# A change to a kernel

A Trainium2 kernel in raw Bass. Each change is traced through the code before it is run; then its result is given, and at the end why.

## The inputs

From the reference program:

~~~python
kernel_name = 'mk_seq_preln_d1_jaxref_r4_0ed402'
~~~

The reference program's inputs, by name, type and shape:

~~~text
L0_attn_x: float32 [4, 1024, 256]
L0_attn_Wq: float32 [256, 256]
L0_attn_bq: float32 [256]
L0_attn_Wk: float32 [256, 256]
L0_attn_bk: float32 [256]
L0_attn_Wv: float32 [256, 256]
L0_attn_bv: float32 [256]
L0_attn_Wo: float32 [256, 256]
L0_attn_bo: float32 [256]
L0_ffn_norm_weight: float32 [256]
L0_ffn_gate_weight: bfloat16 [8, 256]
L0_ffn_gate_bias: bfloat16 [8]
L0_ffn_mlp1_weight: bfloat16 [8, 512, 256]
L0_ffn_mlp1_bias: bfloat16 [8, 512]
L0_ffn_mlp2_weight: bfloat16 [8, 256, 256]
L0_ffn_mlp2_bias: bfloat16 [8, 256]
~~~

## The kernel

This version passes the check below. Parts that the changes do not touch are left out, as marked.

~~~python
from contextlib import ExitStack
import concourse.bass as bass
from concourse import mybir
FP32 = mybir.dt.float32
FP32R = mybir.dt.float32r
BF16 = mybir.dt.bfloat16
INT32 = mybir.dt.int32
ALU = mybir.AluOpType
ACT = mybir.ActivationFunctionType
AX_X = mybir.AxisListType.X
P = 128
B, L, E = 4, 1024, 256
H, HD = 16, 16
NE, TOPK, FI = 8, 2, 256
LIMIT, ALPHA, EPS = 7.0, 1.702, 1e-5
CT = E // P
TT = L // P
HG = 4
NG = H // HG
KT = L // P
STEPS = NG * KT
C = 512
NCH = L // C
TC = C // P
NF = 2 * NE
SROWS = 6 * HD
MROWS = 2
VW = HD + 1
SCALE = HD ** -0.5
SAFE_SCORE = 60.0
Q_PARTS = (0, 0, 0, 1, 1, 2)
K_PARTS = (0, 1, 2, 0, 1, 0)
def looped(value):
    return not isinstance(value, int)
def block_kernel(nc, x, wqk, bqk, wv, bv, wo, bo, nw, gate, gate_b, w1, b1, w2, b2, rope, ident_in, heads_in, rank_in,
                 out, safe_score=SAFE_SCORE):
    PREP = {}
    POST = {}
    EXPERTS = {}
    def place(table, step, half, *stages):
        table.setdefault((step, half), []).extend(stages)
    place(PREP, 0, 0, ("x_in", 0))
    place(PREP, 1, 0, ("stats1", 0))
    place(PREP, 1, 1, ("rstd1", 0))
    place(PREP, 2, 1, ("xn", 0))
    place(PREP, 3, 1, ("xT", 0))
    place(PREP, 4, 0, ("xT", 1))
    for a, t in enumerate((5, 8, 11, 15)):
        place(PREP, t, 0, ("qk", a))
        place(PREP, t, 1, ("rope", a))
        place(PREP, t + 2, 0, ("part1", a))
        place(PREP, t + 2, 1, ("length", a))
        place(PREP, t + 3, 0, ("part2", a))
        place(PREP, t + 3, 1, ("part3", a))
    place(PREP, 18, 0, ("v", 0))
    place(PREP, 21, 0, ("v", 1))
    place(PREP, 19, 1, ("guard", 0))
    place(POST, 0, 1, ("x1_in", 0))
    place(POST, 2, 0, ("x1_b", 0))
    place(POST, 6, 0, ("wo", 0))
    place(POST, 7, 0, ("wo", 1))
    place(POST, 8, 0, ("stats2", 0))
    place(POST, 8, 1, ("rstd2", 0))
    place(POST, 9, 1, ("xc", 0))
    place(POST, 10, 0, ("ss", 0))
    place(POST, 10, 1, ("ms", 0))
    place(POST, 11, 0, ("rrms", 0))
    place(POST, 11, 1, ("nf", 0))
    place(POST, 12, 0, ("nfT", 0))
    place(POST, 12, 1, ("logits", 0))
    place(POST, 13, 0, ("gates1", 0))
    place(POST, 13, 1, ("etop", 0))
    place(POST, 14, 0, ("gates2", 0))
    place(POST, 16, 0, ("combT", 0))
    place(POST, 16, 1, ("b2", 0))
    place(POST, 17, 0, ("b2", 1))
    FFN0, LAG = 13, 4
    for f in range(NF + LAG):
        step = FFN0 + f * 3 // 2
        if f >= LAG:
            place(EXPERTS, step, 0, ("down", f - LAG))
        if 1 <= f <= NF:
            place(EXPERTS, step, 0, ("tanh", f - 1))
            place(EXPERTS, step, 1, ("hidden", f - 1))
        if f < NF:
            place(EXPERTS, step, 1, ("up", f))
    FINAL = step
    place(EXPERTS, FINAL, 1, ("final", 0))
    FILLS = ("xT", "qk", "v", "length", "wo", "nfT", "logits", "combT", "b2")
    PREP_FILLS = sum(st in FILLS for l in PREP.values() for st, _ in l)
    POST_FILLS = sum(st in FILLS for l in POST.values() for st, _ in l)
    class Beside:
        def at(self, base, b, n, prep, post):
            self.n, self.last = base, None
            if looped(base) or base:
                for step in range(STEPS):
                    for half in range(2):
                        for _ in self.stages(b, n, step, half, prep, post, False):
                            pass
                self.n = base
        def stages(self, b, n, step, place, prep, post, late):
            todo = []
            after, before, before2 = (b + 1, n), ((b, n - 1) if n else (b - 1, NCH - 1)), (b - 1, n)
            if late:
                todo += [(st, a, before2) for st, a in EXPERTS.get((step + STEPS, place), [])]
            if prep:
                todo += [(st, a, after) for st, a in PREP.get((step, place), [])]
            if post:
                todo += [(st, a, before) for st, a in POST.get((step, place), [])]
                todo += [(st, a, before) for st, a in EXPERTS.get((step, place), [])]
            for st, a, (batch, chunk) in todo:
                k = (self.n, self.last)
                if st in FILLS:
                    self.n, self.last = self.n + 1, (st, a, NCH * batch + chunk)
                yield st, a, batch, chunk, k
    ctx = ExitStack()
    with ctx:
        def sb(name, shape, dt):
            return ctx.enter_context(nc.sbuf_tensor(name, shape, dt))
        def ps(name, shape, dt):
            return ctx.enter_context(nc.psum_tensor(name, shape, dt))
        def sem(name):
            return ctx.enter_context(nc.semaphore(name))
        def scratch(name, shape, dt):
            return nc.dram_tensor(name, shape, dt, kind="Internal").ap()
        qk_scr = scratch("qk_scr", (B, 2, 3, E, L), BF16)
        m_scr = scratch("m_scr", (B, MROWS, H, L), BF16)
        o_scr = scratch("o_scr", (B * NCH, NG, P, C), FP32)
        rec_scr = scratch("rec_scr", (B * NCH, NG, HG, C), FP32)
        wqk_sb = sb("wqk_sb", [P, CT, 2 * E], FP32)
        bqk_sb = sb("bqk_sb", [P, 4], FP32)
        wv_sb = sb("wv_sb", [P, CT, E], FP32)
        bv_sb = sb("bv_sb", [P, E], FP32)
# ... lines 134 to 150 left out
        X = sb("X", [P, TC, E], FP32)
        xn = sb("xn", [P, TC, E], FP32)
        xnT = sb("xnT", [P, CT, C], FP32)
        qb = sb("qb", [P, 2, C], FP32)
# ... lines 155 to 159 left out
        V = sb("V", [P, KT, H, VW], FP32)
# ... lines 161 to 163 left out
        O = sb("O", [P, 2, C], FP32)
# ... lines 165 to 170 left out
        X1s = sb("X1s", [P, 2, TC, E], FP32)
        xc = sb("xc", [P, 2, TC, E], BF16)
        nf = sb("nf", [P, TC, E], BF16)
        x2b = sb("x2b", [P, TC, E], BF16)
        nfT = sb("nfT", [P, CT, C], BF16)
        acc = sb("acc", [P, TC, E], FP32)
        combT = sb("combT", [NE, C], FP32)
        W1 = sb("W1", [P, 2, CT, 2 * FI], BF16)
        W2b = sb("W2b", [P, 2, CT * E], BF16)
# ... lines 180 to 187 left out
        mv1, mv2 = sb("mv1", [P, TC, 2], FP32), sb("mv2", [P, TC, 2], FP32)
        var1, rstd1, var2, rstd2, ss, ms, rrms, top1, top2, pickm, dtop, etop, w_1, w_2 = (
            sb(n, [P, TC], FP32) for n in ("var1", "rstd1", "var2", "rstd2", "ss", "ms", "rrms", "top1", "top2",
                                           "pickm", "dtop", "etop", "w_1", "w_2"))
        sqs = sb("sqs", [P, E], FP32)
        nsq = sb("nsq", [P, 2, 4], FP32)
# ... lines 194 to 200 left out
        S = ps("S", [P, 2, 2 * C], FP32)
        OP = ps("OP", [P, C], FP32)
        A = ps("A", [P, C], FP32)
        BB = ps("BB", [P, C], FP32)
        D = ps("D", [P, C], FP32)
        c_ld, c_set, passed = sem("c_ld"), sem("c_set"), sem("passed")
        d_full = sem("d_full")
# ... lines 208 to 211 left out
        scr_w = [sem("scr_w0"), sem("scr_w1")]
        nrm_red, nsq_s, nsqa_s, bound_s, flag_s = (sem(n) for n in ("nrm_red", "nsq_s", "nsqa_s", "bound_s", "flag_s"))
        vn_s, v_s = sem("vn_s"), sem("v_s")
        ex_ld = [sem("ex_ld0"), sem("ex_ld1")]
# ... lines 216 to 218 left out
        o_ev, o_w, o_r, sum_r, rec_s, rec_w, rec_r, on_s = (
            sem(n) for n in ("o_ev", "o_w", "o_r", "sum_r", "rec_s", "rec_w", "rec_r", "on_s"))
        x1_ld, x1_b, x1_s, stat2, aggr2, var2_s, rstd2_s, xc_s, ss_s, ms_s, rrms_s, nf_s, nfT_s = (
            sem(n) for n in ("x1_ld", "x1_b", "x1_s", "stat2", "aggr2", "var2_s", "rstd2_s", "xc_s", "ss_s", "ms_s",
                             "rrms_s", "nf_s", "nfT_s"))
        gating, dtop_s, etop_s, comb_s, combT_s, acc_s = (
# ... lines 225 to 229 left out
        N_LOADS = 16
        N_CONST_SET = 10
        STACK = 16 * (2 * len(Q_PARTS) + 1)
        EX_STACK = 16 * 2 * len(Q_PARTS)
        GATES1, GATING = 13, 18
        PAIRS = 2 * STEPS
        x_v = x.rearrange("b (n t p) c -> (b n) p t c", p=P, t=TC)
        out_v = out.rearrange("b (n t p) c -> (b n) p t c", p=P, t=TC)
        def wait_apart(engine, *waits):
            for signal, value in waits:
                engine.wait_ge(signal, value)
                engine.sem_inc(passed, 1)
        FILLED0 = NCH * PREP_FILLS
        FILLED1 = FILLED0 + NCH * PREP_FILLS + POST_FILLS
        LOOP_FILLS = NCH * (PREP_FILLS + POST_FILLS)
        FILLED3 = FILLED1 + 2 * LOOP_FILLS
        FILLED4 = FILLED3 + NCH * POST_FILLS
        def run(engine, beside, stage, attend, start, turn):
            beside.at(0, 0, 0, False, False)
            for n in range(NCH):
                for step in range(STEPS):
                    for place in range(2):
                        for now in beside.stages(-1, n, step, place, True, False, False):
                            stage(*now)
            start()
            turn(0)
            def body(b, prep, base):
                beside.at(base, b - 1, NCH - 1, True, looped(b) or b >= 1)
                for n in range(NCH):
                    w = NCH * b + n
                    for s in range(STEPS):
                        def aside(place):
                            for now in beside.stages(b, n, s, place, prep, looped(b) or w >= 1, looped(b) or w >= 2):
                                stage(*now)
                        attend(b, n, s, prep, aside)
                if prep:
                    turn(b + 1)
# ... lines 267 to 270 left out
            beside.at(FILLED4, B - 1, NCH - 1, False, True)
            for step in range(FINAL + 1):
                for place in range(2):
                    attend(B, 0, step, False, None, place)
                    left = (B, 0, step, place, False, True, True) if step < STEPS else (B, 1, step - STEPS, place, False, False, True)
                    for now in beside.stages(*left):
                        stage(*now)
        block = ctx.enter_context(nc.Block())
        @block.sync
        def _(sp):
            loads = (
                (wqk_sb[:, :, :], wqk.rearrange("(c p) n -> p c n", p=P)), (bqk_sb[:, :], bqk),
                (wv_sb[:, :, :], wv.rearrange("(c p) n -> p c n", p=P)), (bv_sb[:, :], bv[None, :].to_broadcast([P, E])),
                (wo_sb[:, :, :], wo.rearrange("(c p) n -> p c n", p=P)), (bo_sb[:, :], bo[None, :].to_broadcast([P, E])),
                (nw_sb[:, :], nw[None, :].to_broadcast([P, E])),
                (gate_sb[:, :, :], gate.rearrange("(c p) n -> p c n", p=P)),
                (gate_b_sb[:, :], gate_b[None, :].to_broadcast([P, NE])),
                (b1_sb[:, :, :, :], b1), (b2_sb[:, :], b2), (cos_sb[:, :], rope[0]), (sin_sb[:, :], rope[1]),
                (ident[:, :], ident_in), (rank[:, :], rank_in[None, :].to_broadcast([P, NE])), (same_head_f[:, :], heads_in),
            )
            assert len(loads) == N_LOADS
            def stack(b, n, g, signal, shifts):
                for blk, (qp, kp) in enumerate(zip(Q_PARTS, K_PARTS)):
                    rows, ch = slice(HD * blk, HD * (blk + 1)), slice(HG * HD * g, HG * HD * (g + 1))
                    sp.dma_start(Qs[rows, g % 2, :, :],
                                 qk_scr[b, 0, qp, ch, C * n:C * (n + 1)].rearrange("(j d) t -> d j t", d=HD)).then_inc(signal, 16)
                    sp.dma_start(Ks[rows, g % 2, :, :],
                                 qk_scr[b, 1, kp, ch, :].rearrange("(j d) t -> d j t", d=HD)).then_inc(signal, 16)
                if shifts:
                    sp.dma_start(Qs[SROWS:SROWS + MROWS, g % 2, :, :],
                                 m_scr[b, :, HG * g:HG * (g + 1), C * n:C * (n + 1)]).then_inc(signal, 16)
            def flag_of(b):
                return sp.value_load(exact_flag[0:1, bass.ds(b, 1)], min_val=0, max_val=1)
            def stage(st, a, bb, n, filling):
                k = filling[0]
                u = NCH * bb + n
                if st == "x_in":
                    if looped(u) or u >= 1:
                        sp.wait_ge(xn_s, TC * u)
                    sp.dma_start(X[:, :, :], x_v[bass.ds(u, 1)].rearrange("o p t c -> (o p) t c")).then_inc(x_ld, 16)
                elif st == "part3":
                    sp.wait_ge(qk_p3, 4 * u + a + 1)
                    sp.dma_start(qk_scr[bb, a // 2, :, P * (a % 2):P * (a % 2 + 1), C * n:C * (n + 1)]
                                 .rearrange("a p t -> p a t"), parts[:, a % 2, :, :]).then_inc(scr_w[a % 2], 16)
                elif st == "x1_in":
                    if looped(bb) or bb:
                        sp.wait_ge(acc_s, 2 * u)
                    sp.dma_start(X1s[:, n, :, :], x_v[bass.ds(u, 1)].rearrange("o p t c -> (o p) t c")).then_inc(x1_ld, 16)
                elif st == "up":
                    e, it = divmod(a, 2)
                    if it == 1 and e + 2 < NE:
                        wait_apart(sp, (m1_mm, 4 * NE * u + 4 * (e + 1)), (w2_s, NE * u + e + 1))
                        load_expert(e + 2)
                    if a == NF - 1:
                        wait_apart(sp, (m1_mm, 4 * NE * (u + 1)), (w2_s, NE * (u + 1)))
                        load_expert(0)
                        load_expert(1)
                elif st == "final":
                    sp.wait_ge(x2_s, 2 * (u + 1))
                    sp.dma_start(out_v[bass.ds(u, 1)].rearrange("o p t c -> (o p) t c"), acc[:, :, :]).then_inc(out_w, 16)
            def load_expert(e):
                sp.dma_start(W1[:, e % 2, :, :], w1[e]).then_inc(w1_ld[e % 2], 16)
                sp.dma_start(W2b[:, e % 2, :], w2[e]).then_inc(w2_ld[e % 2], 16)
            def output_way(b, n, g, kt, place):
                u = NCH * b + n
                G = NG * u + g
# ... lines 337 to 339 left out
                if (kt, place) == (1, 1):
                    wait_apart(sp, (o_w, 16 * (G + 1)))
                    for j in range(HG):
                        r = 32 * j + HD
                        sp.dma_start(sums_c[32 * j:32 * (j + 1), :],
                                     o_scr[bass.ds(u, 1), g, r:r + 1, :].rearrange("o h (j t) -> (o h j) t", t=16)).then_inc(sum_r, 16)
                    if g == 0 and (looped(u) or u >= 1):
                        wait_apart(sp, (x1_s, 2 * u))
                    for j in range(HG):
# ... lines 349 to 354 left out
                if (kt, place) == (4, 0):
                    wait_apart(sp, (rec_w, 16 * (G + 1)))
                    if g % 2 == 0 and (looped(u) or u >= 1 or g):
                        wait_apart(sp, (on_s, 2 * u + g // 2))
                    for j in range(HG):
# ... lines 360 to 363 left out
            def attend(b, n, s, prep, aside, place=None):
                g, kt = divmod(s, KT)
                for pl in range(2) if place is None else (place,):
                    if not (isinstance(b, int) and b == 0 and n == 0 and g == 0) and s < STEPS:
                        if g:
                            output_way(b, n, g - 1, kt, pl) if b is not B or g == 0 else None
# ... lines 370 to 373 left out
                    if aside is not None:
                        aside(pl)
                if aside is not None and kt == KT - 1:
                    done = 2 * KT * (NG * (NCH * b + n) + g + 1)
                    if g < 2 or n == 0:
# ... lines 379 to 384 left out
            def start():
                for slot in range(2):
                    load_expert(slot)
            def turn(b):
                wait_apart(sp, (scr_w[0], 64 * (b + 1)), (scr_w[1], 64 * (b + 1)), (flag_s, b + 1), (m_zero, 16 * B))
                with sp.If(flag_of(b) > 0):
                    if not (isinstance(b, int) and b == 0):
                        wait_apart(sp, (s_done, NCH * PAIRS * b))
                    for n in range(NCH):
# ... lines 394 to 420 left out
        def _(pe):
            mm = nc.tensor.matmul
            def read_of(st, a, u):
                return {"xT": (xnT_s, 2 * u + a + 1), "qk": (qk_b, 4 * u + a + 1), "length": (nrm_red, 4 * u + a + 1),
                        "v": (vn_s, 2 * u + a + 1), "wo": (x1_s, 2 * u + a + 1), "nfT": (nfT_s, u + 1),
                        "logits": (gating, GATING * u + 1), "combT": (combT_s, u + 1), "b2": (acc_s, 2 * u + a + 1)}[st]
            def stage(st, a, bb, n, filling):
# ... lines 428 to 436 left out
                elif st == "qk":
# ... lines 438 to 440 left out
                    last.then_inc(d_full, 1)
                elif st == "length":
                    pe.wait_ge(qk_sq, 4 * u + a + 1)
                    mm(D[:, :], same_head[:, :], sq[:, :], start=True, stop=True).then_inc(d_full, 1)
                elif st == "v":
# ... lines 446 to 449 left out
                    last.then_inc(d_full, 1)
                elif st == "wo":
                    pe.wait_ge(on_s, 2 * (u + 1))
                    for t in range(2):
# ... lines 454 to 457 left out
                    last.then_inc(d_full, 1)
                elif st == "nfT":
                    pe.wait_ge(nf_s, TC * (u + 1))
                    for c in range(CT):
                        for t in range(TC):
                            last = nc.tensor.transpose(D[:, :].bitcast(BF16)[:, C * c + P * t:C * c + P * (t + 1)],
                                                       nf[:, t, P * c:P * (c + 1)], identb[:, :])
                    last.then_inc(d_full, 1)
                elif st == "logits":
                    pe.wait_ge(nfT_s, u + 1)
                    for t in range(TC):
                        for c in range(CT):
                            last = mm(D[:, NE * t:NE * (t + 1)], nfT[:, c, P * t:P * (t + 1)], gate_sb[:, c, :],
                                      start=c == 0, stop=c == CT - 1)
                    last.then_inc(d_full, 1)
                elif st == "combT":
                    pe.wait_ge(comb_s, 3 * (u + 1))
                    for t in range(TC):
                        last = nc.tensor.transpose(D[0:NE, P * t:P * (t + 1)], comb[:, t, :], ident[:, :])
                    last.then_inc(d_full, 1)
                elif st == "b2":
                    pe.wait_ge(combT_s, u + 1)
                    for t in range(2):
                        tok = P * (2 * a + t)
                        last = mm(D[:, E * t:E * (t + 1)], combT[:, tok:tok + P], b2f[:, :], start=True, stop=True)
                    last.then_inc(d_full, 1)
                elif st == "up":
                    expert_up(a, u)
                elif st == "down":
                    expert_down(a, u)
            def expert_up(f, u):
                e, it = divmod(f, 2)
                if it == 0:
                    pe.wait_ge(w1_ld[e % 2], 16 * (4 * u + e // 2 + 1))
                if f == 0:
                    pe.wait_ge(nfT_s, u + 1)
                if f >= LAG:
                    pe.wait_ge(m2_ev, 2 * (NF * u + f - LAG + 1))
                elif f:
                    pe.wait_ge(g_s, NF * u + f)
                for gl, bank in ((0, A), (1, BB)):
                    if gl and f:
                        pe.wait_ge(l_s, NF * u + f)
                    for c in range(CT):
                        last = mm(bank[:, :], W1[:, e % 2, c, FI * gl + P * it:FI * gl + P * (it + 1)], nfT[:, c, :],
                                  start=c == 0, stop=c == CT - 1)
                    last.then_inc(m1_mm, 1)
            def expert_down(m, u):
                e, hh = divmod(m, 2)
                if hh == 0:
                    pe.wait_ge(lo_s, NF * u + m + 2)
                    pe.wait_ge(w2_s, NE * u + e + 1)
                if m + LAG <= NF:
                    pe.wait_ge(g_s, NF * u + m + LAG)
                else:
                    pe.wait_ge(m2_ev, 2 * (NF * u + m))
                for q in range(2):
                    tok = P * (2 * hh + q)
# ... lines 516 to 520 left out
            def scores(b, n, s, j2):
                g, kt = divmod(s, KT)
                u = NCH * b + n
                if j2 == 0 and kt == 0:
                    pe.wait_ge(st_ld[g % 2], STACK * (2 * u + g // 2 + 1))
                if s or n or looped(b) or b:
                    pe.wait_ge(exp_done, PAIRS * u + 2 * s + j2 - 1)
                for i in range(2):
                    j = 2 * j2 + i
                    last = mm(S[:, j2, C * i:C * (i + 1)], Ks[0:SROWS + MROWS, g % 2, j, P * kt:P * (kt + 1)],
                              Qs[0:SROWS + MROWS, g % 2, j, :], start=True, stop=True)
                last.then_inc(s_done, 1)
            def values(b, n, s):
                g, kt = divmod(s, KT)
                u = NCH * b + n
                pe.wait_ge(exp_done, PAIRS * u + 2 * (s + 1))
                if n == 0 and g == 0:
                    pe.wait_ge(v_s, KT * b + kt + 1)
                if kt == 0 and (g or n or looped(b) or b):
                    pe.wait_ge(o_ev, NG * u + g)
                for j in range(HG):
                    last = mm(OP[32 * j:32 * j + VW, :], V[:, kt, HG * g + j, :], probs[:, s % 2, C * j:C * (j + 1)],
                              start=kt == 0, stop=kt == KT - 1)
                last.then_inc(av_done, 1)
            def attend(b, n, s, prep, aside, place=None):
                if aside is None:
                    return
                after = (b, n, s + 1) if s + 1 < STEPS else (b, n + 1, 0) if n + 1 < NCH else None
                if after:
                    scores(*after, 0)
                aside(0)
                if after:
                    scores(*after, 1)
                values(b, n, s)
                aside(1)
            def turn(b):
                wait_apart(pe, (flag_s, b + 1))
                flag = pe.value_load(exact_flag[0:1, bass.ds(b, 1)], min_val=0, max_val=1)
                with pe.If(flag > 0):
                    if not (isinstance(b, int) and b == 0):
                        wait_apart(pe, (exp_done, NCH * PAIRS * b))
                    for n in range(NCH):
# ... lines 563 to 577 left out
                    wait_apart(pe, (m_set, 2 * (b + 1)))
                with pe.If(flag < 1):
                    pe.sem_inc(ex_mm, 128)
                    pe.sem_inc(ex_t, 1)
# ... lines 582 to 587 left out
        def _(act):
            def stage(st, a, bb, n, filling):
                k = filling[0]
                u = NCH * bb + n
                if st == "xT" and a == 0:
                    act.wait_ge(d_full, k + 1)
                    nc.scalar.copy(xnT[:, 0, :], D[:, :]).then_inc(xnT_s, 1)
                elif st == "qk":
                    act.wait_ge(d_full, k + 1)
                    if looped(u) or u or a >= 2:
                        act.wait_ge(qk_sw, 4 * u + a - 1)
                        act.wait_ge(qk_cos, 4 * u + a - 1)
                    nc.scalar.activation(qb[:, a % 2, :], D[:, :], ACT.Identity, bias=bqk_sb[:, a:a + 1]).then_inc(qk_b, 1)
                elif st == "part1":
                    act.wait_ge(qk_rot, 4 * u + a + 1)
                    if looped(u) or u or a >= 2:
                        act.wait_ge(scr_w[a % 2], 32 * u + 16 * (a // 2))
                    nc.scalar.copy(parts[:, a % 2, 0, :], rot[:, a % 2, :]).then_inc(qk_p1, 1)
                    if looped(u) or u or a:
                        act.wait_ge(nrm_red, 4 * u + a)
                    nc.scalar.activation(sq[:, :], rot[:, a % 2, :], ACT.Square).then_inc(qk_sq, 1)
                elif st == "part2":
                    act.wait_ge(qk_r1, 4 * u + a + 1)
                    nc.scalar.copy(parts[:, a % 2, 1, :], sw[:, a % 2, :]).then_inc(qk_p2, 1)
                elif st == "ss":
                    for t in range(TC):
                        act.wait_ge(xc_s, TC * u + t + 1)
                        if t:
                            act.wait_ge(ss_s, TC * u + t)
                        nc.scalar.activation(sqs[:, :], xc[:, n, t, :], ACT.Square, accum_out=ss[:, t:t + 1]).then_inc(ss_s, 1)
                elif st == "nfT":
                    act.wait_ge(d_full, k + 1)
                    nc.scalar.copy(nfT[:, :, :].rearrange("p c t -> p (c t)"), D[:, :].bitcast(BF16)).then_inc(nfT_s, 1)
                elif st == "etop":
                    act.wait_ge(dtop_s, u + 1)
                    nc.scalar.activation(etop[:, :], dtop[:, :], ACT.Exp).then_inc(etop_s, 1)
                elif st == "tanh":
                    act.wait_ge(g_s, NF * u + a + 1)
                    if looped(u) or u or a >= 2:
                        act.wait_ge(act_s, NF * u + a - 1)
                    nc.scalar.activation(th_sb[:, a % 2, :], g_sb[:, a % 2, :], ACT.Tanh, scale=ALPHA / 2).then_inc(th_s, 1)
            def exps(b, n, s, j2):
                u = NCH * b + n
                act.wait_ge(s_done, PAIRS * u + 2 * s + j2 + 1)
                if j2 == 0 and (s >= 2 or n or looped(b) or b):
                    act.wait_ge(av_done, STEPS * u + s - 1)
                nc.scalar.activation(probs[:, s % 2, 2 * C * j2:2 * C * (j2 + 1)], S[:, j2, :], ACT.Exp,
                                     scale=SCALE).then_inc(exp_done, 1)
            def attend(b, n, s, prep, aside, place=None):
                if aside is None:
                    return
                if n == 0 and s == 0:
                    exps(b, 0, 0, 0)
                    exps(b, 0, 0, 1)
# ... lines 642 to 651 left out
        def _(pool):
            tt = nc.gpsimd.tensor_tensor
            def stage(st, a, bb, n, filling):
                k = filling[0]
                u = NCH * bb + n
                if st == "rstd1":
                    pool.wait_ge(var1_s, u + 1)
                    tt(rstd1[:, :], var1[:, :], half_pow[:, :], ALU.pow).then_inc(rstd1_s, 1)
                elif st == "rope":
                    cols, q = slice(C * n, C * (n + 1)), a % 2
                    pool.wait_ge(qk_b, 4 * u + a + 1)
# ... lines 663 to 670 left out
                    tt(rot[:, q, :], rot[:, q, :], sw[:, q, :], ALU.add).then_inc(qk_rot, 1)
                elif st == "length":
                    pool.wait_ge(qk_p1, 4 * u + a + 1)
                    tt(sw[:, a % 2, :], rot[:, a % 2, :], parts[:, a % 2, 0, :], ALU.subtract).then_inc(qk_r1, 1)
                elif st == "guard" and n == NCH - 1:
                    wait_apart(pool, (nsq_s, bb + 1))
                    nc.gpsimd.partition_all_reduce(nsqa[:, :], nsq2[:, :], P, bass.bass_isa.ReduceOp.max).then_inc(nsqa_s, 1)
                elif st == "x1_b":
                    wait_apart(pool, (x1_ld, 16 * (u + 1)))
                    tt(X1s[:, n, :, :], X1s[:, n, :, :], bo_sb[:, None, :].to_broadcast([P, TC, E]), ALU.add).then_inc(x1_b, 1)
                elif st == "rstd2":
                    pool.wait_ge(var2_s, u + 1)
                    tt(rstd2[:, :], var2[:, :], half_pow[:, :], ALU.pow).then_inc(rstd2_s, 1)
                elif st == "rrms":
                    pool.wait_ge(ms_s, u + 1)
                    tt(rrms[:, :], ms[:, :], half_pow[:, :], ALU.pow).then_inc(rrms_s, 1)
                elif st == "hidden":
                    e, it = divmod(a, 2)
                    if it == 0:
                        wait_apart(pool, (w2_ld[e % 2], 16 * (4 * u + e // 2 + 1)))
                        if looped(u) or u or e >= 2:
                            wait_apart(pool, (m2_mm, NF * u + 2 * (e - 1)))
                        nc.gpsimd.tensor_scalar(W2[:, e % 2, :], W2b[:, e % 2, :], 1.0, 1.0, ALU.mult, ALU.mult).then_inc(w2_s, 1)
                    if looped(u) or u or e >= 2:
                        pool.wait_ge(m2_mm, NF * u + 2 * (e - 1))
                    pool.wait_ge(hi_s, NF * u + a + 1)
                    tt(act_lo[:, e % 2, it, :], act_sb[:, a % 2, :], act_hi[:, e % 2, it, :].bitcast(FP32),
                       ALU.subtract).then_inc(lo_s, 1)
            def attend(b, n, s, prep, aside, place=None):
                g, kt = divmod(s, KT)
                if kt == 5 and place in (None, 0) and g % 2 == 0 and s < STEPS \
                        and not (isinstance(b, int) and b == 0 and n == 0 and g == 0):
                    u, c = (NCH * b + n, 0) if g else (NCH * b + n - 1, 1)
                    if b is not B or g == 0:
                        pool.wait_ge(rec_r, 64 * (NG * u + 2 * (c + 1)))
                        pool.wait_ge(o_r, 64 * (NG * u + 2 * (c + 1)))
                        tt(Op[:, c, :], Op[:, c, :], rec_b[:, :], ALU.mult).then_inc(on_s, 1)
                if aside is not None:
                    aside(0)
                    aside(1)
            pool.wait_ge(c_ld, 16 * N_LOADS)
            pool.wait_ge(c_set, N_CONST_SET)
            run(pool, Beside(), stage, attend, lambda: None, lambda b: None)
        @block.vector
        def _(dve):
            v = nc.vector
            def norm_stats(src, st, mv, var, stat_s, aggr_s, var_s, u):
                for t in range(TC):
                    v.bn_stats(st[:, t, :], src[:, t, :]).then_inc(stat_s, 1)
                for t in range(TC):
                    wait_apart(dve, (stat_s, TC * u + t + 1))
                    v.bn_aggr(mv[:, t, :], st[:, t, :]).then_inc(aggr_s, 1)
                dve.wait_ge(aggr_s, TC * (u + 1))
                v.tensor_scalar(var[:, :], mv[:, :, 1], EPS, None, ALU.add).then_inc(var_s, 1)
            def stage(st, a, bb, n, filling):
                k = filling[0]
                u = NCH * bb + n
                if st == "stats1":
                    dve.wait_ge(x_ld, 16 * (u + 1))
                    norm_stats(X, st1, mv1, var1, stat1, aggr1, var1_s, u)
                elif st == "xn":
                    dve.wait_ge(rstd1_s, u + 1)
                    for t in range(TC):
                        v.tensor_scalar(xn[:, t, :], X[:, t, :], mv1[:, t, 0:1], rstd1[:, t:t + 1],
                                        ALU.subtract, ALU.mult).then_inc(xn_s, 1)
                elif st == "xT" and a == 1:
                    dve.wait_ge(d_full, k + 1)
                    v.tensor_copy(xnT[:, 1, :], D[:, :]).then_inc(xnT_s, 1)
                elif st == "rope":
                    wait_apart(dve, (qk_b, 4 * u + a + 1), *([(qk_p3, 4 * u + a - 1)] if looped(u) or u or a >= 2 else []))
                    v.stream_shuffle(sw[:, a % 2, :], qb[:, a % 2, :], [r ^ 1 for r in range(32)]).then_inc(qk_sw, 1)
                elif st == "part3":
                    dve.wait_ge(qk_p2, 4 * u + a + 1)
                    v.tensor_tensor(parts[:, a % 2, 2, :], sw[:, a % 2, :], parts[:, a % 2, 1, :], ALU.subtract).then_inc(qk_p3, 1)
                elif st == "length":
                    t, hf = divmod(a, 2)
                    dve.wait_ge(d_full, k + 1)
                    v.reduce_max(nsq[:, t, 2 * hf + n:2 * hf + n + 1], D[:, :], AX_X).then_inc(nrm_red, 1)
                elif st == "guard" and n == NCH - 1:
                    v.reduce_max(nsq2[:, :], nsq[:, :, :], AX_X).then_inc(nsq_s, 1)
                    dve.wait_ge(nsqa_s, bb + 1)
                    v.tensor_tensor(bound[:, :], nsqa[:, 0:1], nsqa[:, 1:2], ALU.mult).then_inc(bound_s, 1)
                    dve.wait_ge(bound_s, bb + 1)
                    v.tensor_scalar(exact_flag[:, bass.ds(bb, 1)], bound[:, :],
                                    (safe_score / SCALE) ** 2 / 1.05 if safe_score > 0 else -1.0, None, ALU.is_gt).then_inc(flag_s, 1)
                elif st == "v":
                    if n == 0 and a == 0 and (looped(bb) or bb):
                        dve.wait_ge(v_s, KT * bb)
                    dve.wait_ge(d_full, k + 1)
                    t = TC * n + 2 * a
                    v.tensor_tensor(Vn[:, t:t + 2, :, :], D[:, :].rearrange("p (t h d) -> p t h d", t=2, h=H),
                                    bv_sb[:, :].rearrange("p (h d) -> p h d", h=H)[:, None, :, :].to_broadcast([P, 2, H, HD]),
                                    ALU.add).then_inc(vn_s, 1)
                elif st == "wo":
                    dve.wait_ge(x1_b, u + 1)
                    dve.wait_ge(d_full, k + 1)
                    xh = X1s[:, n, 2 * a:2 * a + 2, :].rearrange("p t c -> p (t c)")
                    v.tensor_tensor(xh, D[:, :], xh, ALU.add).then_inc(x1_s, 1)
                elif st == "stats2":
                    dve.wait_ge(x1_s, 2 * (u + 1))
                    norm_stats(X1s[:, n], st2, mv2, var2, stat2, aggr2, var2_s, u)
                elif st == "xc":
                    dve.wait_ge(rstd2_s, u + 1)
                    for t in range(TC):
                        v.tensor_scalar(xc[:, n, t, :], X1s[:, n, t, :], mv2[:, t, 0:1], rstd2[:, t:t + 1],
                                        ALU.subtract, ALU.mult).then_inc(xc_s, 1)
                elif st == "ms":
                    dve.wait_ge(ss_s, TC * (u + 1))
                    v.tensor_scalar(ms[:, :], ss[:, :], 1.0 / E, EPS, ALU.mult, ALU.add).then_inc(ms_s, 1)
                elif st == "nf":
                    dve.wait_ge(rrms_s, u + 1)
                    for t in range(TC):
                        v.scalar_tensor_tensor(nf[:, t, :], xc[:, n, t, :], rrms[:, t:t + 1], nw_sb[:, :],
                                               ALU.mult, ALU.mult).then_inc(nf_s, 1)
                elif st == "logits":
                    dve.wait_ge(d_full, k + 1)
                    v.tensor_tensor(lgb[:, :, :], D[:, 0:TC * NE].rearrange("p (t e) -> p t e", e=NE),
                                    gate_b_sb[:, None, :].to_broadcast([P, TC, NE]), ALU.add).then_inc(gating, 1)
                elif st == "gates1":
                    gates1(u)
                elif st == "gates2":
                    gates2(u)
                elif st == "combT":
                    dve.wait_ge(d_full, k + 1)
                    v.tensor_copy(combT[:, :], D[0:NE, :]).then_inc(combT_s, 1)
                elif st == "b2":
                    dve.wait_ge(d_full, k + 1)
                    if looped(u) or u:
                        dve.wait_ge(out_w, 16 * u)
                    v.tensor_copy(acc[:, 2 * a:2 * a + 2, :].rearrange("p t c -> p (t c)"), D[:, :]).then_inc(acc_s, 1)
                elif st in ("up", "hidden", "down"):
                    expert(st, a, u)
                elif st == "final":
                    final(u, n)
            def chain(u, k):
                done = [k]
                def link(ins):
                    done[0] += 1
                    ins.then_inc(gating, 1)
                    dve.wait_ge(gating, GATING * u + done[0])
                    return done[0]
                return link
            def over_experts(x):
                return x[:, :, None].to_broadcast([P, TC, NE])
            def gates1(u):
                link = chain(u, 1)
                def first_of(onehot, logits, top):
                    link(v.reduce_max(top[:, :], logits, AX_X))
                    link(v.tensor_tensor(pick[:, :, :], logits, over_experts(top), ALU.is_equal))
                    link(v.tensor_tensor(pick[:, :, :], pick[:, :, :], rank[:, None, :].to_broadcast([P, TC, NE]), ALU.mult))
                    link(v.reduce_max(pickm[:, :], pick[:, :, :], AX_X))
                    return link(v.tensor_tensor(onehot[:, :, :], pick[:, :, :], over_experts(pickm), ALU.is_equal))
# ... lines 823 to 827 left out
                v.tensor_tensor(dtop[:, :], top2[:, :], top1[:, :], ALU.subtract).then_inc(dtop_s, 1)
            def gates2(u):
                link = chain(u, GATES1)
                dve.wait_ge(etop_s, u + 1)
                link(v.tensor_scalar(w_2[:, :], etop[:, :], 1.0, None, ALU.add))
                link(v.reciprocal(w_1[:, :], w_2[:, :]))
                link(v.tensor_tensor(w_2[:, :], w_1[:, :], etop[:, :], ALU.mult))
                link(v.tensor_tensor(oh1[:, :, :], oh1[:, :, :], over_experts(w_1), ALU.mult))
                assert link(v.tensor_tensor(oh2[:, :, :], oh2[:, :, :], over_experts(w_2), ALU.mult)) == GATING
                v.tensor_tensor(comb[:, :, :], oh1[:, :, :], oh2[:, :, :], ALU.add).then_inc(comb_s, 1)
                dve.wait_ge(comb_s, 3 * u + 1)
                v.tensor_scalar(combh[:, :, :], comb[:, :, :], 0.5, None, ALU.mult).then_inc(comb_s, 2)
            def expert(st, f, u):
                e, it = divmod(f, 2)
                q, n = f % 2, NF * u + f
                if st == "up":
                    dve.wait_ge(m1_mm, 2 * n + 1)
                    if looped(u) or u or f >= 2:
# ... lines 846 to 848 left out
                    v.tensor_scalar(l_sb[:, q, :], BB[:, :], b1f[:, e, 1, it:it + 1], 1.0 - LIMIT, ALU.add, ALU.max).then_inc(l_s, 1)
                if st == "down":
                    dve.wait_ge(m2_mm, n + 1)
                    if f == 0:
# ... lines 853 to 855 left out
                    for i in range(2):
                        t = 2 * it + i
                        v.scalar_tensor_tensor(acc[:, t, :], A[:, E * i:E * (i + 1)], combh[:, t, e:e + 1], acc[:, t, :],
                                               ALU.mult, ALU.add).then_inc(m2_ev, 1)
                if st == "hidden":
                    dve.wait_ge(th_s, n + 1)
                    v.scalar_tensor_tensor(th_sb[:, q, :], th_sb[:, q, :], 1.0, g_sb[:, q, :], ALU.add, ALU.mult).then_inc(t1_s, 1)
# ... lines 863 to 869 left out
                    if looped(u) or u or e >= 2:
                        dve.wait_ge(m2_mm, NF * u + 2 * (e - 1))
                    v.tensor_copy(act_hi[:, e % 2, it, :], act_sb[:, q, :]).then_inc(hi_s, 1)
            def final(u, n):
                accv, x1v = (t[:, :, :].rearrange("p t c -> p (t c)") for t in (acc, X1s[:, n]))
                cb, xcv = (t[:, :, :].rearrange("p t c -> p (t c)") for t in (x2b, xc[:, n]))
                dve.wait_ge(m2_ev, 2 * NF * (u + 1))
                v.tensor_copy(cb, accv).then_inc(cb_s, 1)
                dve.wait_ge(cb_s, u + 1)
                v.tensor_tensor(cb, cb, xcv, ALU.add).then_inc(fo_s, 1)
                dve.wait_ge(fo_s, u + 1)
                for hf in range(2):
                    r = slice(C * hf, C * (hf + 1))
                    v.tensor_tensor(accv[:, r], x1v[:, r], cb[:, r], ALU.add).then_inc(x2_s, 1)
            def move_v(b, kt):
                if looped(b) or b >= 0:
                    dve.wait_ge(av_done, NCH * STEPS * b + NCH * STEPS - KT + kt + 1)
                dve.wait_ge(vn_s, 4 * (b + 2))
                v.tensor_copy(V[:, kt, :, 0:HD], Vn[:, kt, :, :]).then_inc(v_s, 1)
            def attend(b, n, s, prep, aside, place=None):
                g, kt = divmod(s, KT)
                first = isinstance(b, int) and b == 0 and n == 0 and g == 0
                if b is not B or g == 0:
                    G = NG * (NCH * b + n) + g - 1
                    if kt == 0 and not first and place in (None, 0):
                        dve.wait_ge(av_done, KT * (G + 1))
                        if G if isinstance(G, int) else True:
                            if looped(G) or G >= 2:
                                dve.wait_ge(o_w, 16 * (G - 1))
                        v.tensor_copy(O[:, (g - 1) % 2, :], OP[:, :]).then_inc(o_ev, 1)
                    if kt == 3 and not first and place in (None, 0):
                        dve.wait_ge(sum_r, 64 * (G + 1))
                        v.reciprocal(rec_c[:, :], sums_c[:, :]).then_inc(rec_s, 1)
                if aside is not None:
                    if n == NCH - 1 and g == NG - 1 and kt and prep:
                        move_v(b, kt - 1)
                    aside(0)
                    aside(1)
            def turn(b):
                move_v(b - 1, KT - 1) if looped(b) or b else [move_v(-1, kt) for kt in range(KT)]
                wait_apart(dve, (flag_s, b + 1))
                flag = dve.value_load(exact_flag[0:1, bass.ds(b, 1)], min_val=0, max_val=1)
                with dve.If(flag > 0):
                    for i in range(128):
                        n, g, j, t = i // 64, i // 16 % NG, i // TC % HG, i % TC
# ... lines 915 to 917 left out
                    wait_apart(dve, (ex_t, b + 1))
                    if not (isinstance(b, int) and b == 0):
                        wait_apart(dve, (m_w, 16 * b))
                    v.tensor_scalar(Mt[:, 0, :], S[0:H, 0, :], -1.0, None, ALU.mult).then_inc(m_set, 1)
                    wait_apart(dve, (m_set, 2 * b + 1))
                    v.scalar_tensor_tensor(Mt[:, 1, :], S[0:H, 0, :], -1.0, Mt[:, 0, :], ALU.mult, ALU.subtract).then_inc(m_set, 1)
                with dve.If(flag < 1):
                    dve.sem_inc(m_set, 2)
                    dve.sem_inc(ex_red, 128)
# ... lines 927 to 939 left out
def layouts(np, d):
    f = lambda n: np.asarray(d[n])
    wq, wk, wv, wo = (f(f"L0_attn_W{n}") for n in "qkvo")
    w1 = f("L0_ffn_mlp1_weight").reshape(NE, CT, P, 2, CT, P)
    w2 = f("L0_ffn_mlp2_weight").reshape(NE, E, CT, P)
    b1 = f("L0_ffn_mlp1_bias").reshape(NE, CT, P, 2)
    return {
# ... lines 947 to 950 left out
        "bv": f("L0_attn_bv"),
        "wo": wo.T,
        "bo": f("L0_attn_bo"),
        "nw": f("L0_ffn_norm_weight"),
# ... lines 955 to 958 left out
        "w2": w2.transpose(0, 3, 2, 1),
        "b2": f("L0_ffn_mlp2_bias"),
    }
def constants(np):
    inv = (1.0 / np.float32(10000.0) ** (np.arange(0, HD, 2, dtype=np.float32) / np.float32(HD))).astype(np.float32)
    ang = (np.arange(L, dtype=np.float32)[:, None] * inv[None, :]).astype(np.float32)
    ang = np.tile(np.repeat(ang, 2, axis=1).T, (P // HD, 1))
    sign = np.where(np.arange(P) % 2 == 0, -1.0, 1.0).astype(np.float32)[:, None]
    head = np.arange(P) // HD
    return {
        "rope": np.stack([np.cos(ang), np.sin(ang) * sign]).astype(np.float32),
        "ident_in": np.eye(P, dtype=np.float32),
        "heads_in": (head[:, None] == head[None, :]).astype(np.float32),
        "rank_in": np.arange(NE, 0, -1).astype(np.float32),
    }
def kernel(**inputs):
# ... lines 975 to 979 left out
    for name, a in {**layouts(_np, inputs), **constants(_np)}.items():
        a = _np.ascontiguousarray(a)
        arrays[f"in_{name}"] = a
        args[name] = nc.dram_tensor(f"in_{name}", a.shape, mybir.dt.from_np(a.dtype), kind="ExternalInput").ap()
    args["out"] = nc.dram_tensor("out_0", (B, L, E), FP32, kind="ExternalOutput").ap()
# ... lines 985 to 988 left out
~~~

## The check

Each version is built for the chip and then run in the instruction-level simulator with its race detector on. The run must end, and the outputs must be finite and agree with the reference within bounds. A version can fail by a data race, a semaphore race, a deadlock, NaN or inf, wrong values, a read of memory that it has not written, or a refusal by the build. The simulator fills memory that was never written with NaN and refuses most reads of bytes that still belong to an earlier tile. The race detector takes semaphore waits and drains, with what follows from them, as order. Queue order serves between TensorE's matmuls and transposes, except in the row-tile case below; on another engine it does not order a compute instruction's write after an earlier compute instruction's read, whatever the distance. It also counts as data races, when nothing orders them, two engines on one PSUM bank and 32-partition quadrant, reads included; two matmuls from different row tiles of one tiling mode into one bank and quadrant; and two Pool instructions in which different Q7 cores both read or both write the same 16 partitions, the cores being counted from each operand's start partition. A wait on an engine's compute instruction covers its earlier compute instructions. Most reads of SBUF or PSUM bytes last written under another tensor's name are refused, padding included.

## Change 1, to the kernel above

~~~diff
--- before.py
+++ after.py
@@ -37,55 +37,55 @@
     PREP = {}
     POST = {}
     EXPERTS = {}
-    def place(table, step, half, *stages):
-        table.setdefault((step, half), []).extend(stages)
-    place(PREP, 0, 0, ("x_in", 0))
-    place(PREP, 1, 0, ("stats1", 0))
-    place(PREP, 1, 1, ("rstd1", 0))
-    place(PREP, 2, 1, ("xn", 0))
-    place(PREP, 3, 1, ("xT", 0))
-    place(PREP, 4, 0, ("xT", 1))
-    for a, t in enumerate((5, 8, 11, 15)):
-        place(PREP, t, 0, ("qk", a))
-        place(PREP, t, 1, ("rope", a))
-        place(PREP, t + 2, 0, ("part1", a))
-        place(PREP, t + 2, 1, ("length", a))
-        place(PREP, t + 3, 0, ("part2", a))
-        place(PREP, t + 3, 1, ("part3", a))
-    place(PREP, 18, 0, ("v", 0))
-    place(PREP, 21, 0, ("v", 1))
-    place(PREP, 19, 1, ("guard", 0))
-    place(POST, 0, 1, ("x1_in", 0))
-    place(POST, 2, 0, ("x1_b", 0))
-    place(POST, 6, 0, ("wo", 0))
-    place(POST, 7, 0, ("wo", 1))
-    place(POST, 8, 0, ("stats2", 0))
-    place(POST, 8, 1, ("rstd2", 0))
-    place(POST, 9, 1, ("xc", 0))
-    place(POST, 10, 0, ("ss", 0))
-    place(POST, 10, 1, ("ms", 0))
-    place(POST, 11, 0, ("rrms", 0))
-    place(POST, 11, 1, ("nf", 0))
-    place(POST, 12, 0, ("nfT", 0))
-    place(POST, 12, 1, ("logits", 0))
-    place(POST, 13, 0, ("gates1", 0))
-    place(POST, 13, 1, ("etop", 0))
-    place(POST, 14, 0, ("gates2", 0))
-    place(POST, 16, 0, ("combT", 0))
-    place(POST, 16, 1, ("b2", 0))
-    place(POST, 17, 0, ("b2", 1))
-    FFN0, LAG = 13, 4
+    def place(table, half, *stages):
+        table.setdefault(divmod(half, 2), []).extend(stages)
+    place(PREP, 0, ("x_in", 0))
+    place(PREP, 3, ("stats1", 0))
+    place(PREP, 4, ("rstd1", 0))
+    place(PREP, 6, ("xn", 0))
+    place(PREP, 7, ("xT", 0))
+    place(PREP, 8, ("xT", 1))
+    for a, h in enumerate((10, 16, 26, 35)):
+        place(PREP, h, ("qk", a))
+        place(PREP, h + 1, ("rope", a))
+        place(PREP, h + 4, ("part1", a))
+        place(PREP, h + 5, ("length", a))
+        place(PREP, h + 6, ("part2", a))
+        place(PREP, h + 7, ("part3", a))
+    place(PREP, 44, ("v", 0))
+    place(PREP, 50, ("v", 1))
+    place(PREP, 43, ("guard", 0))
+    place(POST, 1, ("x1_in", 0))
+    place(POST, 4, ("x1_b", 0))
+    place(POST, 12, ("wo", 0))
+    place(POST, 13, ("wo", 1))
+    place(POST, 15, ("stats2", 0))
+    place(POST, 16, ("rstd2", 0))
+    place(POST, 18, ("xc", 0))
+    place(POST, 19, ("ss", 0))
+    place(POST, 20, ("ms", 0))
+    place(POST, 21, ("rrms", 0))
+    place(POST, 22, ("nf", 0))
+    place(POST, 23, ("nfT", 0))
+    place(POST, 24, ("logits", 0))
+    place(POST, 25, ("gates1", 0))
+    place(POST, 26, ("etop", 0))
+    place(POST, 28, ("gates2", 0))
+    place(POST, 30, ("combT", 0))
+    place(POST, 32, ("b2", 0))
+    place(POST, 33, ("b2", 1))
+    FFN0, LAG = 27, 3
     for f in range(NF + LAG):
-        step = FFN0 + f * 3 // 2
+        h = FFN0 + 3 * f
+        if 1 <= f <= NF:
+            place(EXPERTS, h, ("hidden", f - 1))
         if f >= LAG:
-            place(EXPERTS, step, 0, ("down", f - LAG))
-        if 1 <= f <= NF:
-            place(EXPERTS, step, 0, ("tanh", f - 1))
-            place(EXPERTS, step, 1, ("hidden", f - 1))
+            place(EXPERTS, h, ("down", f - LAG))
         if f < NF:
-            place(EXPERTS, step, 1, ("up", f))
-    FINAL = step
-    place(EXPERTS, FINAL, 1, ("final", 0))
+            place(EXPERTS, h + 1, ("up", f))
+            place(EXPERTS, h + 2, ("tanh", f))
+    FINAL = (h + 1) // 2
+    place(EXPERTS, h + 1, ("final", 0))
     FILLS = ("xT", "qk", "v", "length", "wo", "nfT", "logits", "combT", "b2")
     PREP_FILLS = sum(st in FILLS for l in PREP.values() for st, _ in l)
     POST_FILLS = sum(st in FILLS for l in POST.values() for st, _ in l)
~~~

### Trace

**Step 1. Inventory of the diff.**
- `place` now takes one half index and stores it under `divmod(half, 2)`, so half h is step h//2, place h%2.
- PREP moves: `stats1` (1,0) to (1,1), `rstd1` to (2,0), `xn` to (3,0); `xT` stays at (3,1) and (4,0). The `qk` starts become halves 10, 16, 26, 35, with the chain at +1, +4, +5, +6, +7. It touches D, `qb`, `rot`, `sw`, `parts`, `sq`.
- `v` moves from steps 18 and 21 to halves 44 and 50, and `guard` from (19,1) to half 43. They touch D, `Vn`, `vn_s`, `nsq_s`, `flag_s`.
- POST moves from `wo` at 12 to `b2` at 32 and 33.
- EXPERTS: FFN0 27 in halves, LAG 4 to 3, three halves per f, order hidden, down, up, tanh. It touches A, BB, `act_hi`, `th_sb`, `m2_ev`, `g_s`.
- The line that sets FINAL and the place of `final` change.

**Step 2. The `place` helper.** Half 10 gives (5,0) and half 35 gives (17,1). `stages` looks up `(step, place)` with place 0 or 1, so the keys match. The number of FILLS entries is unchanged: 2 xT, 4 qk, 4 length, 2 v in PREP. The FILLED constants follow from the tables.

**Step 3. The PREP chain.** For a=0: qk 10, rope 11, part1 14, length 15, part2 16, part3 17. For a=1: qk 16, rope 17, part1 20, part3 23. For a=2: qk 26 to part3 33. For a=3: qk 35, length 40, part3 42. Does any stage wait on a later one?
- DVE `rope` needs `qk_p3` at 4u+a-1. For a=2 this is part3 of a=0 and for a=3 part3 of a=1, at halves 17 and 23, before 27 and 36.
- ACT `qk` for a≥2 waits `qk_sw` and `qk_cos` for a-2, issued at `rope` 11 and 17.
- ACT `part1` waits `nrm_red` at 4u+a. For a=1 that is length 15 against half 20.

The printed waits all point backward. `guard` at 43 follows the last length at 40.

**Step 4. The experts with LAG 3.** Stage f sits at h=27+3f.
- First trips: up0 at 28, up1 at 31, up2 at 34, then h=36 holds hidden 2 and down 0, and up3 is at 37. PE `expert_up(3)` waits `m2_ev` at 2(NF·u+1), that is down 0, placed at 36. It closes.
- Down 0 waits `g_s` at NF·u+3, produced by up 0 to 2, and `lo_s` at NF·u+2, produced by hidden 0 and 1 at halves 30 and 33.
- Middle trip f=9: hidden 8 (e=4) waits `m2_mm` at NF·u+6, downs 0 to 5. Down 5 is placed at f=8, earlier. Down 6 follows in the same half and waits `lo_s` at 8, hidden 7.
- Last trips: m=13 satisfies m+LAG<=NF and waits `g_s` at 16. m=14 and m=15 wait `m2_ev` at 28 and 30 past the base. Bank A is therefore evacuated before reuse.
- tanh f at h+2 waits `act_s` at NF·u+f-1; hidden f-2 is at h-3. Closed. Some DVE waits in `expert` are left out and are not judged.

**Step 5. The tail.** For f=18, h=81, so down 15 is at (40,1), FINAL is 82//2=41, and `final` is at (41,0). Late stages map to halves 17 and 18 of the next chunk. The epilogue's `range(FINAL + 1)` reaches step 41. Could the next chunk's up0 overwrite A too early? It waits `nfT_s`, which follows `nf` on DVE at half 22, after `final` waited `m2_ev` at 2·NF·(u+1). Covered.

**Step 6. POST.** `wo` at 12 waits `on_s` at 2(u+1). Pool issues the second product at kt 5 of g 0 in the next chunk, before step 6. `b2` at 32 precedes down 0 at 36. `gates1` 25, `etop` 26, `gates2` 28, `combT` 30 keep their order, and hidden 0 comes after `gates2`. No reversed wait is visible.

**Step 7. The `v` stages against `move_v`.** Half 50 is (25,0). Who needs both `v` stages of a batch?
- DVE `attend` has `if n == NCH - 1 and g == NG - 1 and kt and prep: move_v(b, kt - 1)`, before `aside(0)`.
- The first such call is at n=1, g=3, kt=1, hence s=3·8+1=25.
- `move_v` executes `dve.wait_ge(vn_s, 4 * (b + 2))`.

`vn_s` is raised by 1 in DVE stage `v`, the only printed increment. At b=0, the prologue for batch 0 gives 2 chunks × 2 = 4. In body 0, chunk 0 of batch 1 gives halves 44 and 50, total 6. Chunk 1 gives half 44, step 22, total 7. At s=25 the wait asks for 4·2=8. The eighth increment is stage ("v", 1) at key (25,0), emitted by `aside(0)`, the very next call in the same DVE program. The queue stops at the wait and never reaches the instruction that would raise `vn_s`.

Could the stage have run sooner? Before the change it was at step 21, four steps ahead. Now `aside(0)` of step 25 is its only place, and `move_v` precedes it. PE cannot help: it only fills D, and the increment belongs to DVE.

**Step 8. Is the path taken?** The calls to `body` in `run` are left out, but `turn(b + 1)` runs under `if prep`, and batches 1 to 3 have no preparation other than PREP in a body. Thus at least one body with prep true must exist. With a general b the count is 4(b+1)+3 against 4(b+2), one short every time. The prologue is safe: `turn(0)` calls `move_v(-1, kt)` with a wait of 4, and both chunks have given 4.

**Step 9. Weighing.** The PREP chain, expert banks and tail close on printed waits. The fault is a self-wait on the DVE queue at b=0, n=1, s=25, certain on every schedule. No race or wrong value is seen earlier, and outputs are never completed. The forecast is that the simulator stops with DVE blocked on `vn_s` at 7 of 8 and the other engines behind it.

Verdict before the run: it deadlocks (chance of passing: 3 in 100).

### Result

The version failed with a data race.

~~~text
RaceCondition: Single-core race (core 0)
READ(nsq) without proper synchronization with prior op WRITE(nsq) which is DVE instruction #63, but this READ is only synchronized with DVE instructions through #62.
Prior Instruction I-13123 : DVE TensorReduce wait:S[d_full]>=22 out=[dt.float32@nsq_set+7:[[8, 128], [1, 1]]] in=[dt.float32@D_set:[[512, 128], [1, 512]]] op=AluOpType.max axis=AxisListType.X  update:S[nrm_red]++1
Current Instruction I-13126 : DVE TensorReduce out=[dt.float32@nsq2_set:[[2, 128], [1, 2]]] in=[dt.float32@nsq_set:[[8, 128], [4, 2], [1, 4]]] op=AluOpType.max axis=AxisListType.X  update:S[nsq_s]++1
~~~

## Trying a fix

The message names two DVE reductions. #63, waiting `d_full` at 22, is the `length` reduction of a=3 for the second prologue chunk: 12 fills of chunk 0 plus the tenth of chunk 1. It writes `nsq` and raises `nrm_red`; the `guard` reduction then reads `nsq` with no wait. Formerly `v` 0 at (18,0) stood between `length` at (17,1) and `guard` at (19,1). Its `d_full` wait followed a PE fill that, by `read_of`, likely waits `nrm_red`. The change puts `guard` at 43 before `v` 0 at 44, and `part3` at 42 waits only `qk_p2`. The repair must supply that order; a wait on `nrm_red` at 4*(u+1) holds wherever `v` stands. Step 7's `vn_s` self-wait is also real: `v` 1 must precede step 25, so half 49 suits.

~~~diff
--- before.py
+++ after.py
@@ -54,5 +54,5 @@
         place(PREP, h + 7, ("part3", a))
     place(PREP, 44, ("v", 0))
-    place(PREP, 50, ("v", 1))
+    place(PREP, 49, ("v", 1))
     place(PREP, 43, ("guard", 0))
     place(POST, 1, ("x1_in", 0))
@@ -748,4 +748,5 @@
                     v.reduce_max(nsq[:, t, 2 * hf + n:2 * hf + n + 1], D[:, :], AX_X).then_inc(nrm_red, 1)
                 elif st == "guard" and n == NCH - 1:
+                    dve.wait_ge(nrm_red, 4 * (u + 1))
                     v.reduce_max(nsq2[:, :], nsq[:, :, :], AX_X).then_inc(nsq_s, 1)
                     dve.wait_ge(nsqa_s, bb + 1)
~~~

At `guard`, u is the last chunk of the batch, so 4*(u+1) counts all its `length` reductions, each issued earlier on DVE; the wait can close and orders every `nsq` write. Half 49 is (24,1), so the eighth `vn_s` increment precedes `move_v` at step 25. The fill count stays 12 and `v` 1 remains the chunk's last fill. The main risk is an order that left-out expert or rope lines had drawn from the old placement. Chance of passing: 83 in 100.

The patched version passed the check.

The pass (the patched version was not run on a chip) agrees with the `nrm_red` wait curing the race: it is a direct completion wait, without excess order. No run tested either hunk alone, so the `vn_s` hunk rests on the count from the code. The patch gives up one line's place, `v` 1 at half 49 instead of 50. Moving `guard` to half 45, behind `v` 0, would likely restore the old indirect order.

## Why change 1 failed

The rule, from the message and the check, is that DVE queue order does not order this read after the write; a wait has to cover the writer. In the passing kernel the protection was likely indirect, through the `d_full` wait of ("v", 0): `read_of` gives `nrm_red` for `length`, but the lines in which PE waits for it are left out.

The Trainium skill's VectorE page likewise denies that DRAIN makes a read-after-write safe, but reports that one intervening DVE op removed the staleness. Here part3's `tensor_tensor` intervenes, so likely only the checker objects (chip not run).

The trace in hindsight. Step 3 went wrong. It ended with "`guard` at 43 follows the last length at 40", taking issue order on DVE for completion, and tested the waits only for deadlock. Asking which wait proves the last `length` complete before the guard's read would have shown that the wait which used to do so now comes one half too late. Step 9's "No race or wrong value is seen earlier" is therefore false, and so is its forecast that the run stops with DVE blocked on `vn_s`.

The recount of Step 7 holds: `vn_s` stands at 7 when `move_v` asks for 8. No run showed that deadlock, because the race in the prologue is met first. The patched version removes it, with ("v", 1) at half 49, which is step 24.

To carry over. When stages on one queue other than TensorE's are rescheduled, list for each access that must follow an earlier one on the same engine the wait or drain that covers the earlier one, including indirect waits through another stage's `d_full`, and check that at least one of them still stands before the later access.
